# Expert-output scatter to DRAM: handling of padding rows and the size of the scratch tensor

A Trainium2 kernel in raw Bass, reviewed for correctness before it was run.

## The reference

~~~python
import numpy as np
import jax
import jax.numpy as jnp
def _softmax(x, axis=-1):
    return jax.nn.softmax(x, axis=axis)
def _gelu(x):
    return jax.nn.gelu(x, approximate=True)
def _silu(x):
    return jax.nn.silu(x)
def _sigmoid(x):
    return jax.nn.sigmoid(x)
def _layernorm(x, axis=-1, eps=1e-05):
    m = jnp.mean(x, axis=axis, keepdims=True)
    v = jnp.var(x, axis=axis, keepdims=True)
    return (x - m) / jnp.sqrt(v + eps)
def _scatter_add(tgt, idx, src, axis=0):
    return tgt.at[idx].add(src)
def _segment_sum(src, seg, n):
    return jax.ops.segment_sum(src, seg, n)
kernel_name = 'mk_recurrent_d1_jaxref_r8_319757'
def setup_inputs(seed: int=0):
    np.random.seed(seed)
    _w = jnp.asarray
    def _L0_attn_setup():
        import jax, jax.numpy as jnp
        import numpy as np
        D_MODEL = 128
        N_SCALES = 2
        R_MIN, R_MAX = (0.9, 0.999)
        TH_MIN, TH_MAX = (0.01, 1.0)
        B, S, D_IN = (4, 512, 128)
        D_PER = D_MODEL // N_SCALES
        def _scan_op(q_i, q_j):
            a_i, b_i = q_i
            a_j, b_j = q_j
            return (a_i * a_j, a_j * b_i + b_j)
        key = jax.random.key(seed)
        ks = jax.random.split(key, 16)
        scale = 1.0 / np.sqrt(D_IN)
        inp = {'x': jax.random.normal(ks[0], (B, S, D_IN), jnp.float32)}
        k = 1
        for i in range(N_SCALES):
            inp[f'W_re{i}'] = jax.random.normal(ks[k], (D_IN, D_PER), jnp.float32) * scale
            k += 1
            inp[f'b_re{i}'] = jnp.zeros((D_PER,), jnp.float32)
            inp[f'W_im{i}'] = jax.random.normal(ks[k], (D_IN, D_PER), jnp.float32) * scale
            k += 1
            inp[f'b_im{i}'] = jnp.zeros((D_PER,), jnp.float32)
        inp['W_gate'] = jax.random.normal(ks[k], (D_MODEL, D_MODEL), jnp.float32) * (1.0 / np.sqrt(D_MODEL))
        inp['b_gate'] = jnp.zeros((D_MODEL,), jnp.float32)
        return inp
    _L0_attn_in = _L0_attn_setup()
    def _L0_ffn_setup():
        import jax, jax.numpy as jnp
        import numpy as np
        B, T, D = (1, 128, 128)
        E, S, H = (8, 2, 512)
        key = jax.random.key(seed)
        kx, kg, k1, k2, k3 = jax.random.split(key, 5)
        X = jax.random.normal(kx, (B, T, D), jnp.float32)
        Wg = jax.random.normal(kg, (D, E), jnp.float32) * 0.02
        bg = jnp.zeros((E,), jnp.float32)
        W1 = jax.random.normal(k1, (E, D, H), jnp.float32) * 0.02
        W3 = jax.random.normal(k3, (E, D, H), jnp.float32) * 0.02
        W2 = jax.random.normal(k2, (E, H, D), jnp.float32) * 0.02
        return {'X': X, 'Wg': Wg, 'bg': bg, 'W1': W1, 'W2': W2, 'W3': W3}
    _L0_ffn_in = _L0_ffn_setup()
    _d = {'L0_attn_x': _L0_attn_in['x'], 'L0_attn_W_re0': _L0_attn_in['W_re0'], 'L0_attn_b_re0': _L0_attn_in['b_re0'], 'L0_attn_W_im0': _L0_attn_in['W_im0'], 'L0_attn_b_im0': _L0_attn_in['b_im0'], 'L0_attn_W_re1': _L0_attn_in['W_re1'], 'L0_attn_b_re1': _L0_attn_in['b_re1'], 'L0_attn_W_im1': _L0_attn_in['W_im1'], 'L0_attn_b_im1': _L0_attn_in['b_im1'], 'L0_attn_W_gate': _L0_attn_in['W_gate'], 'L0_attn_b_gate': _L0_attn_in['b_gate'], 'L0_ffn_Wg': _L0_ffn_in['Wg'], 'L0_ffn_bg': _L0_ffn_in['bg'], 'L0_ffn_W1': _L0_ffn_in['W1'], 'L0_ffn_W2': _L0_ffn_in['W2'], 'L0_ffn_W3': _L0_ffn_in['W3']}
    _x0 = _d['L0_attn_x']
    _d['L0_attn_x'] = jax.random.normal(jax.random.fold_in(jax.random.key(seed), 1), (16, 256, 128), dtype=_x0.dtype)
    del _x0
    return _d
def reference(L0_attn_x, L0_attn_W_re0, L0_attn_b_re0, L0_attn_W_im0, L0_attn_b_im0, L0_attn_W_re1, L0_attn_b_re1, L0_attn_W_im1, L0_attn_b_im1, L0_attn_W_gate, L0_attn_b_gate, L0_ffn_Wg, L0_ffn_bg, L0_ffn_W1, L0_ffn_W2, L0_ffn_W3):
    def _L0_attn_ref(x, W_re0, b_re0, W_im0, b_im0, W_re1, b_re1, W_im1, b_im1, W_gate, b_gate):
        import jax, jax.numpy as jnp
        import numpy as np
        D_MODEL = 128
        N_SCALES = 2
        R_MIN, R_MAX = (0.9, 0.999)
        TH_MIN, TH_MAX = (0.01, 1.0)
        B, S, D_IN = (4, 512, 128)
        D_PER = D_MODEL // N_SCALES
        def _scan_op(q_i, q_j):
            a_i, b_i = q_i
            a_j, b_j = q_j
            return (a_i * a_j, a_j * b_i + b_j)
        r_vals = np.linspace(R_MAX, R_MIN, N_SCALES)
        th_vals = np.linspace(TH_MIN, TH_MAX, N_SCALES)
        Ws = [(W_re0, b_re0, W_im0, b_im0), (W_re1, b_re1, W_im1, b_im1)]
        h_scales = []
        for i in range(N_SCALES):
            r = float(r_vals[i])
            theta = float(th_vals[i])
            a_c = np.complex64(r * np.exp(1j * theta))
            W_re, b_re, W_im, b_im = Ws[i]
            b = (x @ W_re + b_re + 1j * (x @ W_im + b_im)).astype(jnp.complex64) * (1.0 - r)
            a = jnp.full(b.shape, a_c, dtype=jnp.complex64)
            _, h = jax.lax.associative_scan(_scan_op, (a, b), axis=1)
            h_scales.append(h.real)
        h = jnp.concatenate(h_scales, axis=-1)
        gate = jax.nn.sigmoid(h @ W_gate + b_gate)
        return gate * h
    def _L0_ffn_ref(X, Wg, bg, W1, W2, W3):
        import jax, jax.numpy as jnp
        import numpy as np
        B, T, D = (1, 128, 128)
        E, S, H = (8, 2, 512)
        logits = jnp.einsum('btd,de->bte', X, Wg) + bg
        topv, topi = jax.lax.top_k(logits, S)
        w = jax.nn.softmax(topv, axis=-1)
        xs = X[:, :, None, :] * w[..., None]
        out = X
        for e in range(E):
            h = jax.nn.silu(jnp.einsum('btsd,dh->btsh', xs, W1[e])) * jnp.einsum('btsd,dh->btsh', xs, W3[e])
            y = jnp.einsum('btsh,hd->btsd', h, W2[e])
            mask = (topi == e)[..., None]
            out = out + jnp.where(mask, y, 0.0).sum(axis=2)
        return out
    x = L0_attn_x
    xn = _layernorm(x, axis=-1)
    s = _L0_attn_ref(xn, L0_attn_W_re0, L0_attn_b_re0, L0_attn_W_im0, L0_attn_b_im0, L0_attn_W_re1, L0_attn_b_re1, L0_attn_W_im1, L0_attn_b_im1, L0_attn_W_gate, L0_attn_b_gate)
    g = _silu(_L0_ffn_ref(xn, L0_ffn_Wg, L0_ffn_bg, L0_ffn_W1, L0_ffn_W2, L0_ffn_W3))
    x = x + s * g
    return x
_drawn_inputs = setup_inputs
def setup_inputs(seed=0):
    import zlib
    import numpy as np
    out = dict(_drawn_inputs(seed))
    spreads = {'L0_attn_b_re0': (0.0, 0.8),
     'L0_attn_b_im0': (0.0, 0.8),
     'L0_attn_b_re1': (0.0, 0.8),
     'L0_attn_b_im1': (0.0, 0.8),
     'L0_attn_b_gate': (0.0, 0.8),
     'L0_ffn_bg': (0.0, 0.8)}
    factors = {'L0_attn_W_re0': 8.0,
     'L0_attn_W_im0': 8.0,
     'L0_attn_W_gate': 8.0,
     'L0_ffn_Wg': 8.0,
     'L0_ffn_W1': 8.0,
     'L0_ffn_W2': 8.0,
     'L0_ffn_W3': 8.0}
    for name, (base, spread) in spreads.items():
        noise = np.random.default_rng([zlib.crc32(name.encode()), seed]).standard_normal(out[name].shape)
        drawn = base * np.exp(spread * noise) if base else spread * noise
        out[name] = jnp.asarray(drawn.astype(out[name].dtype))
    for name, factor in factors.items():
        out[name] = (out[name] * factor).astype(out[name].dtype)
    return out
~~~

## The kernel before

This version failed with a data race:

~~~text
RaceCondition: Single-core race (core 0)
WRITE(y_dram) without proper synchronization with prior op WRITE(y_dram) that updates y_out0 to 288, but this WRITE only waited on y_out0 >= 272. Both are SDMA packets (numbered per (queue, engine) ring, over the whole run, in the order their producers registered them): prior is packet #132 on SWDGE queue 0 (qPoolDynamic) engine 0; current is packet #133 on SWDGE queue 0 (qPoolDynamic) engine 0: same ring (engine 0), but no packet from #132 up to (not including) #133 carries DMB or WB, and a bit on the later packet itself orders nothing before it. Remedy: DMB or WB on the earlier packet (or on [cut]
Prior Instruction I-1860 :  PL DMACopy out=[dt.float32@y_dram_set:[[128, 8320], [1, 128]]] in=[dt.float32@y_set:[[512, 128], [1, 128]], dt.uint32@row_set+128:[[516, 128], [1, 1]], R[Pool_last_index_1858]] queue=qPoolDynamic mode=Copy oob_is_err=True cce_op=AluOpType.bypass single_packet=False ant_dge_precooked=False  update:S[y_out0]+=16
Current Instruction I-1867 :  PL DMACopy out=[dt.float32@y_dram_set:[[128, 8320], [1, 128]]] in=[dt.float32@y_set+128:[[512, 128], [1, 128]], dt.uint32@row_set+257:[[516, 128], [1, 1]], R[Pool_last_index_1865]] queue=qPoolDynamic mode=Copy oob_is_err=True cce_op=AluOpType.bypass single_packet=False ant_dge_precooked=False  update:S[y_out1]+=16
~~~

Parts that the change does not touch are left out, as marked.

~~~python
from contextlib import ExitStack
import numpy as np
import concourse.bass as bass
import concourse.mybir as mybir
F32 = mybir.dt.float32
F32R = mybir.dt.float32r
BF16 = mybir.dt.bfloat16
I32 = mybir.dt.int32
U32 = mybir.dt.uint32
ALU = mybir.AluOpType
ACT = mybir.ActivationFunctionType
X = mybir.AxisListType.X
P = 128
B, S, D = 16, 256, 128
TOK = B * S
NT = TOK // P
E, K, HID = 8, 2, 512
NC = HID // P
SC = 2
DP = D // SC
UW = 2 * SC * DP
GT = 8
NG = NT // GT
GB = GT // 2
HT4 = GT // 2
ROW = D + 1
REG = TOK + P
IDLE = E * REG
J = K * TOK // P + E
RING = 4
EW = 3 * HID
DUMP = K * TOK
EPS = 1e-5
LOWEST = -3.0e38
R_VALS = np.linspace(0.999, 0.9, SC)
TH_VALS = np.linspace(0.01, 1.0, SC)
def mixing_tables():
    blocks = np.zeros((P, SC, 2, 2, P), np.float64)
    sums = np.zeros((2, SC, S), np.float64)
    lag = np.arange(P)[None, :] - np.arange(P)[:, None]
    for i in range(SC):
        a = complex(np.complex64(float(R_VALS[i]) * np.exp(1j * float(TH_VALS[i]))))
        powers = float(np.float32(1.0 - float(R_VALS[i]))) * np.exp(np.log(a) * np.arange(S))
        for part, f in enumerate((powers.real, -powers.imag)):
            blocks[:, i, part, 0] = np.where(lag >= 0, f[np.maximum(lag, 0)], 0.0)
            blocks[:, i, part, 1] = f[lag + P]
            sums[part, i] = np.cumsum(f)
    return blocks.reshape(P, -1).astype(np.float32), sums.reshape(2, -1).astype(np.float32)
def build(nc, x, w_re0, b_re0, w_im0, b_im0, w_re1, b_re1, w_im1, b_im1, w_gate, b_gate,
          w_g, b_g, w1, w2, w3, mix, mix_sums, out):
    rows_dram = nc.dram_tensor("rows_dram", (IDLE + P, ROW), F32).ap()
    y_dram = nc.dram_tensor("y_dram", (K * TOK + P, D), F32).ap()
    xn_dram = nc.dram_tensor("xn_dram", (TOK, D), F32).ap()
    x_tiles = x.rearrange("b (h p) d -> p (b h) d", p=P)
    out_tiles = out.rearrange("b (h p) d -> p (b h) d", p=P)
    xn_tiles = xn_dram.rearrange("(n p) d -> p n d", p=P)
    y_tiles = y_dram[0:K * TOK, :].rearrange("(s n p) d -> p s n d", p=P, s=K)
    ctx = ExitStack()
    with ctx:
        def keep(name, shape, dt):
            return ctx.enter_context(nc.sbuf_tensor(name, shape, dt))
        def sem(name):
            return ctx.enter_context(nc.semaphore(name))
        ident = keep("ident", [P, P], F32)
        ew_hi = keep("ew_hi", [P, E * EW], F32R)
        ew_lo = keep("ew_lo", [P, E * EW], F32R)
        gated = keep("gated", [P, NT, D], F32)
        plan = keep("plan", [1, 2 * J + E], I32)
        banks = [ctx.enter_context(nc.psum_tensor(f"bank{i}", [P, 512], F32)) for i in range(8)]
        dispatch(nc, sem, banks, ident, ew_hi, ew_lo, gated, plan, rows_dram, xn_tiles, x_tiles,
                 (w_re0, w_im0, w_re1, w_im1), (b_re0, b_im0, b_re1, b_im1), w_gate, b_gate,
                 w_g, b_g, w1, w2, w3, mix, mix_sums)
        x_all = keep("x_all", [P, NT, D], F32)
        xn_all = keep("xn_all", [P, NT, D], F32)
        tail_in = sem("tail_in")
        experts(nc, sem, banks, ident, ew_hi, ew_lo, plan, rows_dram, y_dram, x_tiles, xn_tiles,
                x_all, xn_all, tail_in)
        combine(nc, sem, gated, x_all, xn_all, tail_in, y_tiles, out_tiles)
def dispatch(nc, sem, banks, ident, ew_hi, ew_lo, gated, plan, rows_dram, xn_tiles, x_tiles,
             w_proj, b_proj, w_gate, b_gate, w_g, b_g, w1, w2, w3, mix, mix_sums):
    ctx = ExitStack()
    with ctx:
        def sb(name, shape, dt):
            return ctx.enter_context(nc.sbuf_tensor(name, shape, dt))
        PW = UW + E
        ones = sb("ones", [P, P], F32)
        ones_bf = sb("ones_bf", [P, P], BF16)
        ones_r = sb("ones_r", [1, P], F32R)
        before = sb("before", [P, P], BF16)
        first_key = sb("first_key", [P, E], F32)
        region = sb("region", [P, E], F32)
        keep_sum = sb("keep_sum", [P, E, GT + 1], F32)
        half_power = sb("half_power", [P, GT], F32)
        steps = sb("steps", [1, J], F32)
        dest = sb("dest", [P, K * GT], F32)
        pad_row = sb("pad_row", [P, ROW], F32)
        proj_hi = sb("proj_hi", [P, PW], F32R)
        proj_lo = sb("proj_lo", [P, PW], F32R)
        gate_hi = sb("gate_hi", [P, D], F32R)
        gate_lo = sb("gate_lo", [P, D], F32R)
        gbias_raw = sb("gbias_raw", [1, D], F32)
        gbias_hi = sb("gbias_hi", [1, D], F32R)
        gbias_lo = sb("gbias_lo", [1, D], F32R)
        mix_hi = sb("mix_hi", [P, SC * 4 * P], F32R)
        mix_lo = sb("mix_lo", [P, SC * 4 * P], F32R)
        h_bias = sb("h_bias", [P, 2, D], F32)
        g_bias = sb("g_bias", [P, E], F32)
        ew_raw = sb("ew_raw", [P, 2, EW], F32)
        mix_raw = ew_raw[:, 0, 0:SC * 4 * P]
        proj_raw, gate_raw = ew_raw[:, 1, 0:PW], ew_raw[:, 1, PW:PW + D]
        sums = ew_raw[0:2, 1, PW + D:PW + D + SC * S]
        pbias = ew_raw[0:2, 1, PW + D + SC * S:PW + 2 * D + SC * S]
        x_in_sb = sb("x_in_sb", [P, 2, GT, D], F32)
        xn = sb("xn", [P, 2, GT, D], F32)
        stats = sb("stats", [P, GT, 6], F32)
        moments = sb("moments", [P, GT, 2], F32)
        var_eps = sb("var_eps", [P, GT], F32)
        rstd = sb("rstd", [P, GT], F32)
        xt_hi = sb("xt_hi", [P, 2, HT4 * P], F32R)
        xt_lo = sb("xt_lo", [P, 2, HT4 * P], F32R)
        u_hi = sb("u_hi", [P, GT, UW], F32R)
        u_lo = sb("u_lo", [P, GT, UW], F32R)
        h = sb("h", [P, GT, D], F32)
        ht_hi, ht_lo = xt_hi, xt_lo
        rows = sb("rows", [P, 2, K * GT, ROW], F32)
        slot_row = sb("slot_row", [P, 2, K * GT], U32)
        logits = sb("logits", [P, GT, E], F32)
        logits2 = sb("logits2", [P, GT, E], F32)
        key = sb("key", [P, 2, GT, E], F32)
        chosen = sb("chosen", [P, K, GT, E], F32)
        best = sb("best", [P, K, GT], F32)
        best_key = sb("best_key", [P, K, GT], F32)
        gap = sb("gap", [P, GT], F32)
        ratio = sb("ratio", [P, GT], F32)
        denom = sb("denom", [P, GT], F32)
        weight = sb("weight", [P, K, GT], F32)
        mask = sb("mask", [P, E, GT + 1], BF16)
        prefix = sb("prefix", [P, E, GT + 1], BF16)
        position = sb("position", [P, E, GT], F32)
        picked = sb("picked", [P, K, GT, E], F32)
        count = sb("count", [1, E], F32)
        padded = sb("padded", [1, E], I32)
        tiles_i = sb("tiles_i", [1, E], I32)
        tiles_f = sb("tiles_f", [1, E], F32)
        tile_end = sb("tile_end", [1, E], F32)
        jump = sb("jump", [1, E], F32)
        passed, jumped = (ew_raw[0:1, j, 0:J * E].rearrange("p (j e) -> p j e", e=E) for j in range(2))
        plan_f = sb("plan_f", [1, 2, J], F32)
        plan_g = sb("plan_g", [1, J], F32)
        tail_f = sb("tail_f", [1, E], F32)
        xt_bank, u_bank, h_bank = banks[0:2], banks[2:4], banks[4:6]
        pos_bank, gate_bank = banks[6], banks[7]
        consts_in, mix_in = sem("consts_in"), sem("mix_in")
        filled, filled2, made = sem("filled"), sem("filled2"), sem("made")
        split_hi, split_lo = sem("split_hi"), sem("split_lo")
        mix_hi_done, mix_lo_done = sem("mix_hi_done"), sem("mix_lo_done")
        hb_ready, hb_done = sem("hb_ready"), sem("hb_done")
        gb_ready, gb_done = sem("gb_ready"), sem("gb_done")
        x_in = [sem(f"x_in{k}") for k in range(2)]
        w_in = [sem(f"w_in{k}") for k in range(2)]
        xn_out = [sem(f"xn_out{k}") for k in range(2)]
        sent = [sem(f"sent{k}") for k in range(2)]
        stats_seen = sem("stats_seen")
        stats_done, moments_done, var_done = sem("stats_done"), sem("moments_done"), sem("var_done")
        rstd_done, xn_done = sem("rstd_done"), sem("xn_done")
        xt_ready, xt_hi_done, xt_lo_done = sem("xt_ready"), sem("xt_hi_done"), sem("xt_lo_done")
        xt_free = sem("xt_free")
        u_ready, u_hi_done, u_free = sem("u_ready"), sem("u_hi_done"), sem("u_free")
        logits_done = sem("logits_done")
        h_ready, h_free = sem("h_ready"), sem("h_free")
        ht_ready, ht_hi_done = sem("ht_ready"), sem("ht_hi_done")
        gate_ready, gate_free, tanh_done = sem("gate_ready"), sem("gate_free"), sem("tanh_done")
        route = sem("route")
        gap_done, exp_done, weight_done = sem("gap_done"), sem("exp_done"), sem("weight_done")
        prefix_done, pos_ready = sem("prefix_done"), sem("pos_ready")
        idx_done, dest_done = sem("idx_done"), sem("dest_done")
        row0_done, row1_done = sem("row0_done"), sem("row1_done")
        w_hi_done, w_lo_done = sem("w_hi_done"), sem("w_lo_done")
        count_ready, planning, planned = sem("count_ready"), sem("planning"), sem("planned")
        pad_out = sem("pad_out")
        block = ctx.enter_context(nc.Block())
        def groups(eng, body):
            with eng.Fori(0, NG // 2) as r:
                for k in range(2):
                    body(r * 2 + k, r, k)
        @block.sync
        def _(sp):
            for n, w in enumerate(w_proj):
                sp.dma_start(proj_raw[:, n * DP:(n + 1) * DP], w).then_inc(consts_in, 16)
            sp.dma_start(proj_raw[:, UW:PW], w_g).then_inc(consts_in, 16)
            def body(q, r, k):
                sp.dma_start(x_in_sb[:, k], x_tiles[:, bass.ds(q * GT, GT), :]).then_inc(x_in[k], 16)
                for j in range(2):
                    e = q * 2 + j
                    sp.wait_ge(w_lo_done, q * 2)
                    if j == 0:
                        sp.wait_ge(mix_lo_done, 1)
                    else:
                        sp.wait_ge(split_lo, 3)
                        sp.wait_ge(hb_ready, 1)
                    for m, w in enumerate((w1, w3)):
                        sp.dma_start(ew_raw[:, j, m * HID:(m + 1) * HID],
                                     w[bass.ds(e, 1)].rearrange("a p h -> p (a h)")).then_inc(w_in[j], 16)
                    sp.dma_start(ew_raw[:, j, 2 * HID:EW].rearrange("p (c d) -> p c d", c=NC),
                                 w2[bass.ds(e, 1)].rearrange("a (c p) d -> p (a c) d", p=P)).then_inc(w_in[j], 16)
                    if j == 0:
                        sp.wait_ge(xn_done, q * GT + GT)
# ... lines 208 to 220 left out
        def _(pool):
# ... lines 222 to 234 left out
            pool.iota(region[:], [[REG, E]], base=0, channel_multiplier=0,
                      allow_small_or_imprecise_dtypes=True).then_inc(made, 1)
            pool.iota(pad_row[:, D:ROW].bitcast(U32), [[0, 1]], base=DUMP, channel_multiplier=1).then_inc(made, 1)
            pool.iota(dest[:], [[TOK, K], [P, GT]], base=0, channel_multiplier=1,
                      allow_small_or_imprecise_dtypes=True).then_inc(made, 1)
            pool.iota(steps[:], [[1, J]], base=0, channel_multiplier=0,
# ... lines 241 to 247 left out
            for q in range(NG):
# ... lines 249 to 251 left out
                for n in range(K * GT):
# ... lines 253 to 255 left out
                    pool.indirect_dma_start(
                        out=rows_dram[:, :],
                        out_offset=bass.IndirectOffsetOnAxis(ap=slot_row[:, k, at:at + 1], axis=0),
                        in_=rows[:, k, at, :], in_offset=None).then_inc(sent[k], 16)
                    if n == 10 and q + 1 < NG:
                        inverse_deviation(q + 1)
# ... lines 262 to 308 left out
        def _(dve):
# ... lines 310 to 315 left out
            NR = 17
            def body(q, r, k):
# ... lines 318 to 329 left out
                dve.wait_ge(moments_done, q * GT + GT)
                dve.tensor_scalar(var_eps[:], moments[:, :, 1], EPS, None, ALU.add).then_inc(var_done, 1)
                dve.wait_ge(rstd_done, q + 1)
                dve.wait_ge(xn_out[k], r * 16)
# ... lines 334 to 367 left out
                dve.wait_ge(exp_done, q + 1)
                chain(dve.tensor_scalar(denom[:], ratio[:], 1.0, None, ALU.add))
                dve.wait_ge(row1_done, q * GT)
                dve.reciprocal(weight[:, 0], denom[:]).then_inc(weight_done, 1)
# ... lines 372 to 374 left out
                for i in range(GT):
                    dve.tensor_scalar(rows[:, k, i, 0:D], xn[:, k, i], weight[:, 0, i:i + 1], None,
                                      ALU.mult).then_inc(row0_done, 1)
                chain(dve.tensor_copy(rows[:, k, :, D].bitcast(U32), dest[:]))
                dve.tensor_scalar(dest[:], dest[:], float(GT * P), None, ALU.add).then_inc(dest_done, 1)
                dve.wait_ge(pos_ready, q + 1)
                chain(dve.tensor_tensor(position[:], pos_bank[:, 0:E * GT].rearrange("p (e i) -> p e i", e=E),
# ... lines 382 to 423 left out
                dve.wait_ge(planning, done[0])
            dve.wait_ge(count_ready, 1)
            then(dve.tensor_copy(count[:], pos_bank[0:1, 0:E]))
            then(dve.tensor_scalar(padded[:], count[:], float(P - 1), None, ALU.add))
            then(dve.tensor_scalar(tiles_i[:], padded[:], 7, None, ALU.arith_shift_right))
            then(dve.tensor_copy(tiles_f[:], tiles_i[:]))
            then(dve.tensor_tensor_scan(tile_end[:], ones[0:1, 0:E], tiles_f[:], 0.0, ALU.mult, ALU.add))
            then(dve.tensor_scalar(jump[:], tiles_f[:], float(-P), float(REG), ALU.mult, ALU.add))
            then(dve.tensor_tensor(passed, steps[:].unsqueeze(2).broadcast_to([1, J, E]),
                                   tile_end[:].unsqueeze(1).broadcast_to([1, J, E]), ALU.is_ge))
            then(dve.tensor_tensor(jumped, passed, jump[:].unsqueeze(1).broadcast_to([1, J, E]),
                                   ALU.mult))
            then(dve.tensor_reduce(plan_f[:, 0], jumped, X, ALU.add))
            then(dve.tensor_reduce(plan_f[:, 1], passed, X, ALU.add))
            then(dve.scalar_tensor_tensor(out=plan_g[:], in0=steps[:], scalar=float(P), in1=plan_f[:, 0],
                                          op0=ALU.mult, op1=ALU.add))
            dve.tensor_scalar(plan[:, 0:J], plan_g[:], float(IDLE), None, ALU.min).then_inc(planned, 1)
            dve.tensor_scalar(plan[:, J:2 * J], plan_f[:, 1], float(E - 1), float(EW), ALU.min, ALU.mult
                              ).then_inc(planned, 1)
            dve.tensor_tensor(plan[:, 2 * J:], count[:], region[0:1, :], ALU.add).then_inc(planned, 1)
        @block.tensor
        def _(pe):
            def product(to, lhs, rhs, first=True, last=True):
                (a_hi, a_lo), (b_hi, b_lo) = lhs, rhs
                pe.matmul(to, a_hi, b_hi, start=first, stop=False, skip_group_check=True)
                pe.matmul(to, a_hi, b_lo, start=False, stop=False, skip_group_check=True)
                return pe.matmul(to, a_lo, b_hi, start=False, stop=last, skip_group_check=True)
            pe.wait_ge(made, 1)
            pe.sem_inc(xt_free, 2)
            pe.sem_inc(u_free, 2)
            pe.sem_inc(gate_free, 1)
            def mixing(q, tb):
                pe.wait_ge(h_free, q * 2)
                halves = [(0, 1), (1, 0)] if tb else [(0, 0)]
                for i in range(SC):
                    to = h_bank[tb][:].rearrange("p (b s c) -> p b s c", b=GB, s=SC)[:, :, i]
                    terms = [(src, blk, part) for src, blk in halves for part in range(2)]
                    for n, (src, blk, part) in enumerate(terms):
                        at = ((i * 2 + part) * 2 + blk) * P
                        col = (i * 2 + part) * DP
                        u = [t[:].rearrange("p (b t) c -> p t b c", t=2)[:, src, :, col:col + DP]
                             for t in (u_hi, u_lo)]
                        mm = product(to, (mix_hi[:, at:at + P], mix_lo[:, at:at + P]), u,
                                     n == 0, n == len(terms) - 1)
                mm.then_inc(h_ready, 1)
            def body(q, r, k):
                for half in range(2):
                    pe.wait_ge(xn_done, q * GT + (half + 1) * HT4)
                    pe.wait_ge(xt_free, q * 2 + half + 1)
                    for i in range(HT4):
                        t = pe.transpose(xt_bank[half][:, i * P:(i + 1) * P], xn[:, k, half * HT4 + i], ident[:])
                    t.then_inc(xt_ready, 1)
                for i in range(GT):
                    half, at = i // HT4, (i % HT4) * P
                    pe.wait_ge(xt_lo_done, q * 2 + half + 1)
                    pe.wait_ge(u_free, q * GT + i + 1)
                    product(u_bank[i % 2][:, 0:PW], (xt_hi[:, half, at:at + P], xt_lo[:, half, at:at + P]),
                            (proj_hi[:], proj_lo[:])).then_inc(u_ready, 1)
                pe.wait_ge(u_free, q * GT + GT + 2)
                if k == 0:
                    pe.wait_ge(mix_lo_done, 1)
                mixing(q, 0)
                pe.wait_ge(prefix_done, q + 1)
                pe.wait_ge(idx_done, q)
                to = pos_bank[:, 0:E * GT].rearrange("p (e i) -> p e i", e=E)
                pe.matmul(to, before[:], mask[:, :, 1:GT + 1], start=True, stop=False)
                pe.matmul(to, ones_bf[:], prefix[:, :, 0:GT], start=False, stop=True).then_inc(pos_ready, 1)
                mixing(q, 1)
                for half in range(2):
                    pe.wait_ge(h_free, q * 2 + 2)
                    for i in range(HT4):
                        t = pe.transpose(xt_bank[half][:, i * P:(i + 1) * P], h[:, half * HT4 + i], ident[:])
                    t.then_inc(ht_ready, 1)
                for half in range(2):
                    pe.wait_ge(xt_free, q * 2 + half + 3)
                    pe.wait_ge(gate_free, q * 2 + half + 1)
                    to = gate_bank[:].rearrange("p (i d) -> p i d", i=HT4)
                    for n, b in enumerate((gbias_hi, gbias_lo)):
                        pe.matmul(to, ones_r[:], b[:].unsqueeze(1).broadcast_to([1, HT4, D]),
                                  start=(n == 0), stop=False, skip_group_check=True)
                    for i in range(HT4):
                        at = i * P
                        mm = product(gate_bank[:, i * D:(i + 1) * D],
                                     (ht_hi[:, half, at:at + P], ht_lo[:, half, at:at + P]),
                                     (gate_hi[:], gate_lo[:]), False, i == HT4 - 1)
                    mm.then_inc(gate_ready, 1)
            pe.wait_ge(consts_in, 16 * 13)
            for tb in range(2):
                for i in range(SC):
                    mm = pe.matmul(gate_bank[:, tb * D + i * DP:tb * D + (i + 1) * DP],
                                   sums[:, i * S + tb * P:i * S + (tb + 1) * P],
                                   pbias[:, i * DP:(i + 1) * DP], start=True, stop=True)
            mm.then_inc(hb_ready, 1)
            pe.wait_ge(hb_done, 2)
            pe.wait_ge(split_lo, 3)
            pe.wait_ge(split_hi, 4)
            pe.wait_ge(made, 8)
            groups(pe, body)
            pe.wait_ge(route, NG * 17)
            pe.wait_ge(idx_done, NG)
            pe.matmul(pos_bank[:, 0:E], ones_bf[:], mask[:, :, 0], start=True, stop=True).then_inc(count_ready, 1)
def experts(nc, sem, banks, ident, ew_hi, ew_lo, plan, rows_dram, y_dram, x_tiles, xn_tiles,
            x_all, xn_all, tail_in):
    ctx = ExitStack()
    with ctx:
        def sb(name, shape, dt):
            return ctx.enter_context(nc.sbuf_tensor(name, shape, dt))
        row = sb("row", [P, RING, ROW], F32)
        xt_hi = sb("row_t_hi", [P, 2, P], F32R)
        xt_lo = sb("row_t_lo", [P, 2, P], F32R)
        act_a = sb("act_a", [P, 2, HID], F32)
        hid = sb("hid", [P, 2, HID], F32)
        ht_hi = sb("hid_t_hi", [P, 2, HID], F32R)
        ht_lo = sb("hid_t_lo", [P, 2, HID], F32R)
        y = sb("y", [P, RING, D], F32)
        a_bank, c_bank, ht_bank = banks[0:2], banks[2:4], banks[4:6]
        xt_bank, y_bank = banks[6], banks[7]
        row_in = [sem(f"row_in{k}") for k in range(RING)]
        y_out = [sem(f"y_out{k}") for k in range(RING)]
        xt_ready, xt_hi_done, xt_lo_done = sem("e_xt_ready"), sem("e_xt_hi_done"), sem("e_xt_lo_done")
        a_ready, silu_done = sem("a_ready"), sem("silu_done")
        c_ready, hid_done = sem("c_ready"), sem("hid_done")
        ht_ready, ht_hi_done, ht_lo_done = sem("e_ht_ready"), sem("e_ht_hi_done"), sem("e_ht_lo_done")
        y_ready, y_done, y_seen = sem("y_ready"), sem("y_done"), sem("y_seen")
        block = ctx.enter_context(nc.Block())
        def tiles(eng, step):
            for k in range(RING):
                step(k, 0, k)
            with eng.Fori(1, J // RING - 1) as g:
                for k in range(RING):
                    step(g * RING + k, g, k)
            for k in range(RING):
                step(J - RING + k, J // RING - 1, k)
        def at(j, back=0):
            return not isinstance(j, int) or 0 <= j - back < J
        @block.sync
        def _(sp):
            def step(j, g, k):
                start = sp.value_load(plan[0:1, bass.ds(j, 1)], min_val=0, max_val=IDLE)
                sp.wait_ge(y_out[k], g * 16)
                sp.dma_start(row[:, k], rows_dram[bass.ds(start, P), :]).then_inc(row_in[k], 16)
            tiles(sp, step)
        @block.gpsimd
        def _(pool):
            def step(k, g):
                pool.wait_ge(y_done, g * RING + k + 1)
                pool.sem_inc(y_seen, 1)
                pool.indirect_dma_start(
                    out=y_dram[:, :],
                    out_offset=bass.IndirectOffsetOnAxis(ap=row[:, k, D:ROW].bitcast(U32), axis=0),
                    in_=y[:, k], in_offset=None).then_inc(y_out[k], 16)
            with pool.Fori(0, J // RING) as g:
                for k in range(RING):
                    step(k, g)
            for k in range(RING):
                pool.wait_ge(y_out[k], 16 * (J // RING))
        @block.scalar
        def _(act):
            act.preload_act_table(ACT.Silu)
            act.dma_start(x_all[:], x_tiles).then_inc(tail_in, 16)
            act.dma_start(xn_all[:], xn_tiles).then_inc(tail_in, 16)
            def row_hi(j):
                act.wait_ge(xt_ready, j + 1)
                act.activation(xt_hi[:, j_parity(j)], xt_bank[:, 0:P], ACT.Copy).then_inc(xt_hi_done, 1)
            parity = [0]
            def j_parity(j):
                return parity[0]
            def step(j, g, k):
                if isinstance(j, int) and j == 0:
                    parity[0] = 0
                    row_hi(0)
                if at(j, -1):
                    parity[0] = (k + 1) % 2
                    row_hi(j + 1)
                act.wait_ge(a_ready, j + 1)
                if not isinstance(j, int) or j >= 2:
                    act.wait_ge(hid_done, j - 1)
                act.activation(act_a[:, k % 2], a_bank[k % 2][:], ACT.Silu).then_inc(silu_done, 1)
                if at(j, 1):
                    hidden_hi(j - 1, (k - 1) % 2)
            def hidden_hi(j, b):
                act.wait_ge(ht_ready, j + 1)
                if not isinstance(j, int) or j >= 2:
                    act.wait_ge(y_ready, j - 1)
                act.activation(ht_hi[:, b], ht_bank[b][:], ACT.Copy).then_inc(ht_hi_done, 1)
            tiles(act, step)
            hidden_hi(J - 1, (J - 1) % 2)
        @block.vector
        def _(dve):
            def row_lo(j, b):
                dve.wait_ge(xt_hi_done, j + 1)
                dve.tensor_tensor(xt_lo[:, b], xt_bank[:, 0:P], xt_hi[:, b].bitcast(F32), ALU.subtract
                                  ).then_inc(xt_lo_done, 1)
            def hidden_lo(j, b):
                dve.wait_ge(ht_hi_done, j + 1)
                dve.tensor_tensor(ht_lo[:, b], ht_bank[b][:], ht_hi[:, b].bitcast(F32), ALU.subtract
                                  ).then_inc(ht_lo_done, 1)
            def result(j, g, k):
                dve.wait_ge(y_ready, j + 1)
                dve.wait_ge(y_out[k], g * 16)
                dve.tensor_reduce(y[:, k], y_bank[:, 0:2 * D].rearrange("p (a d) -> p d a", a=2), X, ALU.add
                                  ).then_inc(y_done, 1)
            def step(j, g, k):
                if isinstance(j, int) and j == 0:
                    row_lo(0, 0)
                if at(j, -1):
                    row_lo(j + 1, (k + 1) % 2)
                dve.wait_ge(silu_done, j + 1)
                dve.wait_ge(c_ready, j + 1)
                if not isinstance(j, int) or j >= 2:
                    dve.wait_ge(ht_ready, j - 1)
                dve.tensor_tensor(hid[:, k % 2], c_bank[k % 2][:], act_a[:, k % 2], ALU.mult
                                  ).then_inc(hid_done, 1)
                if at(j, 1):
                    hidden_lo(j - 1, (k - 1) % 2)
                if at(j, 2):
                    result(j - 2, g if k >= 2 else g - 1, (k - 2) % RING)
            tiles(dve, step)
            hidden_lo(J - 1, (J - 1) % 2)
            result(J - 2, J // RING - 1, RING - 2)
            result(J - 1, J // RING - 1, RING - 1)
        @block.tensor
        def _(pe):
            def transpose_row(j, g, k):
                pe.wait_ge(row_in[k], g * 16 + 16)
                pe.wait_ge(xt_lo_done, j)
                pe.transpose(xt_bank[:, 0:P], row[:, k, 0:D], ident[:]).then_inc(xt_ready, 1)
            column = {}
            def column_of(j, b):
                column[b] = pe.value_load(plan[0:1, bass.ds(j + J, 1)], min_val=0, max_val=(E - 1) * EW)
            def up(j, b):
                pe.wait_ge(xt_lo_done, j + 1)
                for m, (bank, free, ready) in enumerate(((a_bank[b], silu_done, a_ready),
                                                         (c_bank[b], hid_done, c_ready))):
                    if not isinstance(j, int) or j >= 2:
                        pe.wait_ge(free, j - 1)
                    w = [t[:, bass.ds(column[b] + m * HID, HID)] for t in (ew_hi, ew_lo)]
                    pe.matmul(bank[:], xt_hi[:, b], w[0], start=True, stop=False)
                    pe.matmul(bank[:], xt_hi[:, b], w[1], start=False, stop=False)
                    pe.matmul(bank[:], xt_lo[:, b], w[0], start=False, stop=True).then_inc(ready, 1)
            def transpose_hidden(j, b):
                pe.wait_ge(hid_done, j + 1)
                if not isinstance(j, int) or j >= 2:
                    pe.wait_ge(ht_lo_done, j - 1)
                for c in range(NC):
                    t = pe.transpose(ht_bank[b][:, c * P:(c + 1) * P], hid[:, b, c * P:(c + 1) * P], ident[:])
                t.then_inc(ht_ready, 1)
            def down(j, b, col):
                pe.wait_ge(ht_lo_done, j + 1)
                pe.wait_ge(y_done, j)
                for c in range(NC):
                    w = [t[:, bass.ds(col + (2 * HID + c * D), D)] for t in (ew_hi, ew_lo)]
                    hi, lo = ht_hi[:, b, c * P:(c + 1) * P], ht_lo[:, b, c * P:(c + 1) * P]
                    pe.matmul(y_bank[:, 0:D], hi, w[0], start=(c == 0), stop=False, skip_group_check=True)
                    pe.matmul(y_bank[:, D:2 * D], hi, w[1], start=False, stop=False, skip_group_check=True)
                    mm = pe.matmul(y_bank[:, 0:D], lo, w[0], start=False, stop=(c == NC - 1),
                                   skip_group_check=True)
                mm.then_inc(y_ready, 1)
            def second_column(j):
                return pe.value_load(plan[0:1, bass.ds(j + J, 1)], min_val=0, max_val=(E - 1) * EW)
            def step(j, g, k):
                if isinstance(j, int) and j == 0:
                    transpose_row(0, 0, 0)
                column_of(j, k % 2)
                if at(j, -1):
                    transpose_row(j + 1, g if k < RING - 1 else g + 1, (k + 1) % RING)
                up(j, k % 2)
                if at(j, 1):
                    transpose_hidden(j - 1, (k - 1) % 2)
                if at(j, 2):
                    down(j - 2, k % 2, second_column(j - 2))
            tiles(pe, step)
            transpose_hidden(J - 1, (J - 1) % 2)
            down(J - 2, (J - 2) % 2, second_column(J - 2))
            down(J - 1, (J - 1) % 2, second_column(J - 1))
def combine(nc, sem, gated, x_all, xn_all, tail_in, y_tiles, out_tiles):
    CT = 4
    ctx = ExitStack()
    with ctx:
        def sb(name, shape, dt):
            return ctx.enter_context(nc.sbuf_tensor(name, shape, dt))
        y = sb("y_pair", [P, 2, K, CT * D], F32)
        total = sb("total", [P, 2, CT * D], F32)
        ffn = sb("ffn", [P, 2, CT * D], F32)
        silu = sb("silu", [P, 2, CT * D], F32)
        res = sb("res", [P, 2, CT * D], F32)
        y_in = [sem(f"y_in{k}") for k in range(2)]
        stored = [sem(f"stored{k}") for k in range(2)]
        sum_done, ffn_done, silu_ready = sem("sum_done"), sem("ffn_done"), sem("silu_ready")
        prod_done, res_done = sem("prod_done"), sem("res_done")
        n_chunks = NT // CT
        block = ctx.enter_context(nc.Block())
        def flat(t, c):
            return t[:, bass.ds(c * CT, CT), :].rearrange("p i d -> p (i d)")
        def chunks(eng, body):
            with eng.Fori(0, n_chunks // 2) as r:
                for k in range(2):
                    body(r * 2 + k, r, k)
        @block.sync
        def _(sp):
            def body(c, r, k):
                sp.wait_ge(sum_done, r * 2)
                for s in range(K):
                    sp.dma_start(y[:, k, s].rearrange("p (i d) -> p i d", i=CT),
                                 y_tiles[:, s, bass.ds(c * CT, CT), :]).then_inc(y_in[k], 16)
            chunks(sp, body)
        @block.gpsimd
# ... lines 731 to 765 left out
_INS = ["L0_attn_x", "L0_attn_W_re0", "L0_attn_b_re0", "L0_attn_W_im0", "L0_attn_b_im0", "L0_attn_W_re1",
        "L0_attn_b_re1", "L0_attn_W_im1", "L0_attn_b_im1", "L0_attn_W_gate", "L0_attn_b_gate", "L0_ffn_Wg",
        "L0_ffn_bg", "L0_ffn_W1", "L0_ffn_W2", "L0_ffn_W3"]
def kernel(**inputs):
    import concourse.bacc as bacc
    from concourse.bass_utils import run_bass_kernel_spmd
    nc = bacc.Bacc("TRN2", target_bir_lowering=False, num_devices=1)
    blocks, sums = mixing_tables()
    arrays = {f"in_{name}": np.ascontiguousarray(inputs[name]) for name in _INS}
    arrays["mix_blocks"], arrays["mix_sums"] = blocks, sums
    args = [nc.dram_tensor(name, a.shape, mybir.dt.from_np(a.dtype), kind="ExternalInput").ap()
            for name, a in arrays.items()]
    args.append(nc.dram_tensor("out", (B, S, D), F32, kind="ExternalOutput").ap())
# ... lines 779 to 782 left out
~~~

## The change

Each expert tile holds 128 routed rows, and each row carries its destination index in `y_dram` in its last column. Padding rows, which fill partial tiles and idle tiles, carry an index of `DUMP` or above. The scatter is now bounded at `DUMP - 1` with `oob_is_err=False`, so padding rows are dropped instead of landing in a shared dump area. `y_dram` shrinks to the `K * TOK` real rows, and the final combine reads it whole.

~~~diff
--- before.py
+++ after.py
@@ -48,14 +48,14 @@
     return blocks.reshape(P, -1).astype(np.float32), sums.reshape(2, -1).astype(np.float32)
 def build(nc, x, w_re0, b_re0, w_im0, b_im0, w_re1, b_re1, w_im1, b_im1, w_gate, b_gate,
           w_g, b_g, w1, w2, w3, mix, mix_sums, out):
     rows_dram = nc.dram_tensor("rows_dram", (IDLE + P, ROW), F32).ap()
-    y_dram = nc.dram_tensor("y_dram", (K * TOK + P, D), F32).ap()
+    y_dram = nc.dram_tensor("y_dram", (K * TOK, D), F32).ap()
     xn_dram = nc.dram_tensor("xn_dram", (TOK, D), F32).ap()
     x_tiles = x.rearrange("b (h p) d -> p (b h) d", p=P)
     out_tiles = out.rearrange("b (h p) d -> p (b h) d", p=P)
     xn_tiles = xn_dram.rearrange("(n p) d -> p n d", p=P)
-    y_tiles = y_dram[0:K * TOK, :].rearrange("(s n p) d -> p s n d", p=P, s=K)
+    y_tiles = y_dram.rearrange("(s n p) d -> p s n d", p=P, s=K)
     ctx = ExitStack()
     with ctx:
         def keep(name, shape, dt):
             return ctx.enter_context(nc.sbuf_tensor(name, shape, dt))
@@ -570,9 +570,10 @@
                 pool.sem_inc(y_seen, 1)
                 pool.indirect_dma_start(
                     out=y_dram[:, :],
                     out_offset=bass.IndirectOffsetOnAxis(ap=row[:, k, D:ROW].bitcast(U32), axis=0),
-                    in_=y[:, k], in_offset=None).then_inc(y_out[k], 16)
+                    in_=y[:, k], in_offset=None,
+                    bounds_check=DUMP - 1, oob_is_err=False).then_inc(y_out[k], 16)
             with pool.Fori(0, J // RING) as g:
                 for k in range(RING):
                     step(k, g)
             for k in range(RING):
~~~

## The check

The check is the build for the chip, then a run in the instruction-level simulator with its race detector on. The run must end, and the outputs must be finite and agree with the reference within bounds. The ways it can end:

A. it passes
B. a data race: two accesses to the same memory (SBUF, PSUM or DRAM) that nothing orders, a PSUM bank conflict among them
C. a semaphore race: a wait that different increments can meet, or an increment or clear that is not ordered with a wait and can change what the wait sees
D. deadlock or hang: instructions wait on each other for ever, whether the build finds the cycle, the simulator stops, or the run times out
E. NaN or inf turns up in an output or on the way
F. wrong values: finite, but they differ from the reference by more than the check allows
G. a read of memory that was never written or still holds another tile's data, or an access out of bounds
H. the build refuses the kernel: no space, an operand or instruction that the hardware rules do not allow, or a check of the builder such as low-precision accumulation
I. the chip stops the program with an error

## The review, before the run

**What raced before.** J = 2·4096/128 + 8 = 72 tiles, with a ring of 4, so 18 trips. The prior write brings `y_out0` to 288 = 18·16, which is tile 68. The current write, on `y_out1`, is tile 69. These are the last tiles. Both carried pad indices from `base=DUMP, channel_multiplier=1`, so both wrote rows 8192 and up. Tile 69 knew only `y_out0 >= 272`, which is tile 64. The DMA page of the Trainium skill says that two DMAs on one ring have no write order without a completion wait, so the report is real.

**Is the detector exact?** Neighbouring expert tiles are equally unordered from tile 0 on, and their rows mix both slots (`s*TOK + token`). A whole-tensor or bounding-box footprint would have fired at tiles 0 and 1. Tiles 0 to 68 passed, so real index values are compared.

**After the change.**
- Pad values run from 8192 to 8319 and the bound is 8191. The old instruction already carried a register named `Pool_last_index`, so the bound reads as the last legal index, inclusive. Row 8191 is kept and every pad is dropped.
- Real rows carry `s*TOK + token`, built from the `dest` iota and advanced by `GT * P` per group. Each is unique over 0..8191, so no two tiles share a row.
- Partial tiles write only their real rows. Idle tiles write nothing.
- `y_dram` has 8192 rows. Dropped rows therefore have no address to reach, and `bounds_check` equals the tensor's last row.

**Completion of a fully dropped scatter.** Tiles 69 to 71 may move no data. Waits on `y_out[k]` still need 16 per trip. By the DMA page, all 16 engines of a software-generated DMA post their increment whatever the transfer shape. That page does not mention dropped rows, so this is the main residual dependency.

**Ring reuse.**
- `row[:, k]` is reloaded after `sp.wait_ge(y_out[k], g * 16)`, so the earlier scatter has finished with its indices.
- `y[:, k]` is rewritten after `dve.wait_ge(y_out[k], g * 16)`.
- The scatter waits `y_done >= g*RING + k + 1`. That follows `y_ready`, which follows the `row_in` wait in `transpose_row`.
- Only one scatter per `y_out[k]` is in flight, so a wait cannot be met by a mixture of two.

**Pipeline tail.** PE's `down(J-2)` needs `ht_lo_done >= J-1` and `y_done >= J-2`. DVE supplies both in its step J-1. `hidden_hi(J-1)` needs `y_ready >= J-2`, from `down(J-3)`. There is no cycle.

**Leaving the stage.** Pool waits every `y_out[k]` for 16·18 = 288 before its block ends. The combine loads of `y_dram` come in the next block.

**Uninitialised reads.** Combine reads exactly 8192 rows through `y_tiles`. Every token writes both slots, so nothing is left unwritten. The old dump rows were never read, so dropping them loses nothing. The new `rearrange` yields the same view as the old slice.

**PSUM.** In `y_bank`, the first matmul starts the group and clears the bank. The second half's first matmul has `start=False` and overwrites. This matches the accumulation rule on the skill's PSUM page, and the change leaves it alone.

**Combine.** `y[:, k]` is reloaded after `sum_done >= r*2`, which covers the previous use of both halves. The compute side is elided. The earlier run stopped before this stage, so its failure report does not vouch for it.

**Numerics.** Pad rows never contribute to an output. The hi/lo float32r products and the routing are unchanged.

**Least trusted place.** The scatter with `bounds_check=DUMP - 1, oob_is_err=False`: it depends on the bound being inclusive, on dropped rows being absent from the write footprint, and on increments that still arrive. Each reading is supported above. The unexercised combine comes next.

Chances: A 82%, B 6%, C 1%, D 2%, E 1%, F 3%, G 2%, H 2%, I 1%.

Forecast: A

## The result

The version passed the check.

## Why

**The race that stopped the earlier version is gone because its shared rows are no longer written.** J is 2·4096/128 + 8 = 72, so the ring of 4 makes 18 trips. The report's prior write raises `y_out0` to 288 = 18·16, which is tile 68. The current write, next on the ring and on `y_out1`, is tile 69. It had waited only for `y_out0 >= 272` = 17·16, which is tile 64.

That gap belongs to the end of the pipeline. PE calls `down` for tile j in its step j+2, after `transpose_row` of tile j+3, which waits for that tile's `row_in`. SP issues that load only after `sp.wait_ge(y_out[k], g * 16)`, which for tile j+3 means that the scatter of tile j-1 has landed. Up to tile 68, each scatter is therefore issued after the one before it has landed. Tiles 69 to 71 have no row load three tiles ahead; the last load, for tile 71, waits for tile 67. Tiles 68 to 71 are therefore unordered among themselves. The change adds no ordering there.

What it removes is the overlap. Pads carry `base=DUMP, channel_multiplier=1`, which gives 8192 to 8319, and `bounds_check=DUMP - 1, oob_is_err=False` drops them. Real rows come from the `dest` iota, `[[TOK, K], [P, GT]]`, advanced by `float(GT * P)` per group. Its highest value is 4096 + 3·1024 + 7·128 + 127 = 8191, and each value occurs once.

**The two runs say something about how the footprint is judged.** Tiles 68 and 69 are the first unordered neighbours, so the earlier run's silence at the expert tiles before them says nothing about addresses. The version that passed leaves the same tiles unordered and raises no complaint. So the detector does not treat a scatter as touching the whole of `y_dram`, and dropped rows do not count as writes. How many of tiles 68 to 71 hold real rows is not printed, so these tiles alone do not show whether real rows of unordered tiles are compared row by row.

**The bound is inclusive.** `DUMP - 1` is 8191, a real row, and combine reads all 8192 rows through `y_tiles`. Had row 8191 been dropped, combine would have read a row that nothing writes. The pass rules this out. These slips were not run:
- With `bounds_check=DUMP`, index 8192 would be let through, one row past the smaller tensor.
- With `DUMP - 2`, row 8191 would be lost.
- With `oob_is_err` left as the earlier instruction printed it, `oob_is_err=True`, pads beyond the bound would be errors.

**Dropped rows still complete the count.** SP, DVE and Pool all wait on `y_out[k]`, and Pool ends with `pool.wait_ge(y_out[k], 16 * (J // RING))`, which is 288. The run ended, so every scatter gave its 16, including those that drop pads. If increments had gone missing for dropped rows, that final wait would not have been met.

**Reuse in the ring holds.** SP reloads `row[:, k]` only after `sp.wait_ge(y_out[k], g * 16)`, so the indices and data of the previous scatter are finished with. `y[:, k]` is protected by the same count on DVE. Each `y_out[k]` has one scatter in flight, so no wait can be met by a mixture of two. Pool's final waits put all the scatters before the block that reads `y_tiles`.

**What is not settled.** The earlier report names one pair and stops, so whether later tiles also clashed was not run. Which of tiles 68 and 69 were partial and which idle is not printed. How much margin the values had is not shown either.

## On a chip

The simulator shows that a scatter with dropped rows still raises its semaphore by the full 16. The Trainium skill's page "DMA: Bandwidth & Descriptors" says that on the software-generated path all 16 engines post their increment whatever the transfer shape, but it does not speak of rows dropped by a bounds check. Nothing shown tests that case on a chip.

## The review in hindsight

The forecast was right, but a step under "Is the detector exact?" was not. It took neighbouring tiles as "equally unordered from tile 0 on" and concluded that a coarse footprint "would have fired at tiles 0 and 1". Through SP's waits on `y_out[k]` and PE's program order, the scatters up to tile 68 are ordered one after another, so the place of the earlier failure among the expert tiles is no evidence about the detector. What supports the forecast is the overlap itself: real rows are unique, and the pads, 8192 to 8319, lie above a bound of 8191.

The review also named the three things the change depends on: an inclusive bound, dropped rows absent from the footprint, and increments that still arrive. It left the last as "the main residual dependency", and the run that ended settles it in the simulator.

The error came from not tracing the order through every engine. The waits on `y_done` in Pool and `y_out[k]` in DVE give only the tile four back; the chain through SP, `row_in` and PE gives the tile just before, for all but the last three tiles.

## What to carry to other kernels

When a race comes from padding entries that share dump rows, making their writes vanish can cure it without any new wait, provided the remaining indices are disjoint across everything in flight. Check the bound against the highest real index, the out-of-bounds setting, the size of the shrunken tensor, and that every semaphore count still completes when rows are dropped. Where an earlier run stopped says nothing about how finely the race detector sees addresses if the earlier accesses were ordered by a chain through other engines, so trace that chain first, and look at the last iterations, where a wait made by prefetching drops out.
